# A change to a kernel

A Trainium2 kernel in raw Bass. Each change is traced through the code before it is run; then its result is given, and at the end why.

## The inputs

From the reference program:

~~~python
kernel_name = 'mk_sandwich_d2_jaxref_r8_7ec8b8'
~~~

The reference program's inputs, by name, type and shape:

~~~text
L0_attn_x: float32 [16, 256, 128]
L0_attn_in_proj_w: float32 [128, 512]
L0_attn_conv_w: float32 [256, 4]
L0_attn_conv_b: float32 [256]
L0_attn_x_proj_w: float32 [256, 40]
L0_attn_dt_proj_w: float32 [8, 256]
L0_attn_dt_proj_b: float32 [256]
L0_attn_A_log: float32 [256, 16]
L0_attn_D_param: float32 [256]
L0_attn_out_proj_w: float32 [256, 128]
L0_ffn_wq: float32 [128, 128]
L0_ffn_bq: float32 [128]
L0_ffn_wk: float32 [128, 128]
L0_ffn_bk: float32 [128]
L0_ffn_wv: float32 [128, 128]
L0_ffn_bv: float32 [128]
L0_ffn_wo: float32 [128, 128]
L0_ffn_bo: float32 [128]
L0_ffn_ln1_g: float32 [128]
L0_ffn_ln1_b: float32 [128]
L0_ffn_ln2_g: float32 [128]
L0_ffn_ln2_b: float32 [128]
L0_ffn_wr: float32 [128, 8]
L0_ffn_w1: float32 [8, 128, 512]
L0_ffn_b1: float32 [8, 512]
L0_ffn_w2: float32 [8, 512, 128]
L0_ffn_b2: float32 [8, 128]
L1_attn_W_qkv: float32 [128, 384]
L1_attn_b_qkv: float32 [384]
L1_attn_W_out: float32 [128, 128]
L1_attn_b_out: float32 [128]
L1_ffn_wqkv: float32 [2, 128, 1536]
L1_ffn_q_scale: float32 [2, 64]
L1_ffn_k_scale: float32 [2, 64]
L1_ffn_wo: float32 [2, 512, 128]
L1_ffn_ln_g: float32 [2, 128]
L1_ffn_ln_b: float32 [2, 128]
L1_ffn_w1: float32 [2, 128, 682]
L1_ffn_b1: float32 [2, 682]
L1_ffn_w2: float32 [2, 341, 128]
L1_ffn_b2: float32 [2, 128]
~~~

## The kernel

This version passes the check below. Parts that the changes do not touch are left out, as marked.

~~~python
from contextlib import ExitStack
import numpy as np
import concourse.bass as bass
from concourse import mybir
F32 = mybir.dt.float32
BF16 = mybir.dt.bfloat16
ALU = mybir.AluOpType
ACT = mybir.ActivationFunctionType
AX = mybir.AxisListType
P = 128
NB, T, C = 16, 256, 128
NTOK = NB * T
EPS = 1e-5
def at_least(eng, sem, value):
    if not isinstance(value, int) or value > 0:
        eng.wait_ge(sem, value)
class Steps:
    def __init__(self, eng, sem, per=0):
        self.eng, self.sem, self.per, self.n, self.base = eng, sem, per, 0, 0
# ... lines 20 to 32 left out
    def sb(self, name, shape, dt=F32):
        return self.ctx.enter_context(self.nc.sbuf_tensor(f"{self.tag}_{name}", shape, dt))
    def ps(self, name, shape=(P, 512), dt=F32):
        return self.ctx.enter_context(self.nc.psum_tensor(f"{self.tag}_ps_{name}", list(shape), dt))
    def sem(self, name):
        self.sems.append(self.ctx.enter_context(self.nc.semaphore(f"{self.tag}_{name}")))
        return self.sems[-1]
# ... lines 40 to 49 left out
def layout_mamba(a):
    xp = a["L0_attn_x_proj_w"].reshape(2, P, 40).transpose(1, 0, 2)
    bc = xp[:, :, 8:40]
    sel = np.zeros((96, 32, P), np.float32)
    for k in range(96):
        sel[k, k % 32] = 1.0
    return {
        "ident": np.eye(P, dtype=np.float32),
        "conv_rep": rows(a["L0_attn_conv_w"]),
        "conv_b_col": columns(a["L0_attn_conv_b"]),
        "xp_w": np.ascontiguousarray(np.concatenate([bc, bc, bc, xp[:, :, 0:8]], axis=2)),
        "dt_b_col": columns(a["L0_attn_dt_proj_b"]),
        "A_col": np.ascontiguousarray(a["L0_attn_A_log"].reshape(2, P, 16).transpose(1, 0, 2)),
        "D_col": columns(a["L0_attn_D_param"]),
        "out_w": np.ascontiguousarray(a["L0_attn_out_proj_w"].reshape(2, P, C).transpose(1, 0, 2)),
        "sel": sel.astype(mybir.dt.np(BF16)),
        "sel8": np.ascontiguousarray(sel[:, 0:8, :]).astype(mybir.dt.np(BF16)),
    }
def pad_heads(v, fill=0.0):
    v = v.reshape(v.shape[:-1] + (4, 4, 8))
    out = np.zeros(v.shape[:-1] + (32,), np.float32)
    out[..., :8] = v
    out[..., 8] = fill
# ... lines 73 to 79 stand in the diff
        "bk_pad": np.ascontiguousarray(pad_heads(a["L0_ffn_bk"], fill=1.0).T),
        "bv_row": rows(a["L0_ffn_bv"]),
        "bo_row": rows(a["L0_ffn_bo"]),
        "ln1_g_col": columns(a["L0_ffn_ln1_g"]),
        "ln1_b_col": columns(a["L0_ffn_ln1_b"]),
        "ln2_g_col": columns(a["L0_ffn_ln2_g"]),
        "ln2_b_col": columns(a["L0_ffn_ln2_b"]),
    }
def layout_experts(a):
    fresh = np.ones((P, 16, NTOK // P), np.float32)
    fresh[:, :, 0] = 0.0
    return {
        "upto": np.triu(np.ones((P, P), np.float32)),
        "ones": np.ones((P, P), np.float32),
        "order": np.ascontiguousarray(np.broadcast_to(8.0 - np.arange(8, dtype=np.float32), (P, 8))),
# ... lines 95 to 97 left out
        "b1": np.ascontiguousarray(a["L0_ffn_b1"].reshape(8, 4, P).transpose(2, 0, 1)),
    }
def layout_windows(a):
    bq, wo = a["L1_attn_b_qkv"], a["L1_attn_W_out"].reshape(4, 4, 8, C)
    wide = np.zeros((4, 4, 8, 4, 4, C), np.float32)
    for t in range(4):
        wide[:, t, :, :, t, :] = wo.transpose(0, 2, 1, 3)
    off = np.full((P, 4, P), -1e30, np.float32)
# ... lines 106 to 114 left out
def rotary_tables():
    f = np.float32
    half = np.arange(0, 64, 2, dtype=f)
    inv = (f(1.0) / f(10000.0) ** (half / f(64))).astype(f)
    t = np.arange(T, dtype=f)
# ... lines 120 to 127 left out
def layout_local(a):
    i, j = np.arange(P)[:, None], np.arange(192)[None, :]
    band = np.where((j >= i) & (j <= i + 64), 0.0, -1e30).astype(np.float32)
    down = np.zeros((P, P), np.float32)
    down[np.arange(P - 1), np.arange(1, P)] = 1.0
    carry = np.zeros((P, P), np.float32)
    carry[P - 1, 0] = 1.0
    out = {
        "identb": np.eye(P, dtype=np.float32).astype(mybir.dt.np(BF16)),
# ... lines 137 to 142 left out
    for n in range(2):
        qs, ks = a["L1_ffn_q_scale"][n], a["L1_ffn_k_scale"][n]
        row = np.stack([v for s in (qs, ks) for v in (s, np.concatenate([s[32:], s[:32]]))])
        w1 = np.zeros((P, 2, 384), np.float32)
        w1[:, :, :hid] = a["L1_ffn_w1"][n].reshape(P, 2, hid)
        b1 = np.zeros((2, 384), np.float32)
        b1[:, :hid] = a["L1_ffn_b1"][n].reshape(2, hid)
        w2 = np.zeros((384, C), np.float32)
        w2[:hid] = a["L1_ffn_w2"][n]
        out |= {
# ... lines 153 to 157 left out
            f"b1p_{n}": np.ascontiguousarray(b1.reshape(6, P).T),
# ... lines 159 to 163 left out
def phase_mamba(nc, w, x_dram, x1_dram):
    NG, GT, NCH, SQ = 8, 512, 4, 2
    NS, H, KC = 16, 2, 4
# ... lines 167 to 169 left out
    with ExitStack() as ctx:
# ... lines 171 to 213 left out
        on = m.sb("on", [P, NCH, C])
# ... lines 215 to 220 left out
        w_in = m.sem("w_in")
# ... lines 222 to 234 left out
        with nc.Block() as block:
            @block.sync
            def _(sp):
                for dst, src in ((ident[:, :], w["ident"]), (in_w[:, :], w["L0_attn_in_proj_w"]),
# ... lines 239 to 244 left out
                    sp.dma_start(dst, src).then_inc(w_in, 16)
# ... lines 246 to 260 left out
            def _(pool):
# ... lines 262 to 268 left out
                def step(g, p, s):
# ... lines 270 to 274 left out
                    b2 = bsb[s % 4][:, :].unsqueeze(1).to_broadcast([P, H, GT])
                    nc.gpsimd.tensor_tensor(bu[s % 4][:, :, :], dtu[p][:, :, :], b2, ALU.mult).then_inc(bu_rd, 1)
# ... lines 277 to 291 left out
            def _(pe):
# ... lines 293 to 358 left out
                def body(g, p, first=False, last=False):
                    for s in range(NS):
                        if s + B_AHEAD + 1 < NS:
                            b_row(g, p, s + B_AHEAD + 1)
                        elif not last:
# ... lines 364 to 403 left out
            def _(act):
                act.wait_ge(w_in, 16 * NW)
                nc.scalar.activation(a_neg[:, :, :], a_neg[:, :, :], ACT.Exp).then_inc(a_exp, 1)
                own = Steps(act, act_step, per=3)
# ... lines 408 to 429 left out
                def softplus(g, p):
                    own.turn(g)
                    for h in range(H):
                        act.wait_ge(dt_mm, 2 * g + h + 1)
                        own.mark(nc.scalar.activation(e_abs[:, h, :], pr[h][:, :], ACT.Abs, bias=dt_b[:, h:h + 1]))
                    own.settle()
                    own.mark(nc.scalar.activation(e_abs[:, :, :], e_abs[:, :, :], ACT.Exp, scale=-1.0))
                    own.settle()
# ... lines 438 to 451 left out
                def body(g, p, first=False, last=False):
                    for s in range(NS):
                        if s + B_AHEAD < NS:
                            b_copy(g, p, s + B_AHEAD)
                        elif not last:
                            b_copy(g + 1, 1 - p, s + B_AHEAD - NS)
                        for h in range(H):
                            if s + AHEAD < NS:
                                decay(g, p, s + AHEAD, h)
                            elif not last:
# ... lines 462 to 489 left out
            def _(dve):
# ... lines 491 to 496 left out
                dve.wait_ge(w_in, 16 * NW)
# ... lines 498 to 552 left out
                def times_c(g, p, s):
# ... lines 554 to 557 left out
                    c2 = c_ps[:, :].unsqueeze(1).to_broadcast([P, H, GT])
# ... lines 559 to 626 left out
def phase_attention(nc, w, x1_dram, xa_dram, h2T_dram, logit_dram):
    NH, HD, G, J, HP = 16, 8, 4, 4, 32
    NCH = T // P
    PIECES, LEAD = 4, 4
    with ExitStack() as ctx:
        m = Arena(nc, ctx, "a")
        ident = m.sb("ident", [P, P])
        wq, wk = m.sb("wq", [P, G, P]), m.sb("wk", [P, G, P])
        bq, bk = m.sb("bq", [P, G]), m.sb("bk", [P, G])
        wv, wo = m.sb("wv", [P, C]), m.sb("wo", [P, C])
        bv, bo = m.sb("bv", [P, C]), m.sb("bo", [P, C])
        wr = m.sb("wr", [P, 8])
        g1, b1, g2, b2 = (m.sb(n, [P, 1]) for n in ("g1", "b1", "g2", "b2"))
        mhalf = m.sb("mhalf", [P, NCH])
        xn = m.sb("xn", [P, NB * NCH, C])
        stat, mv = m.sb("stat", [P, NCH, 6]), m.sb("mv", [P, NCH, 2])
        ve, rstd = m.sb("ve", [P, NCH]), m.sb("rstd", [P, NCH])
        ve2, rstd2 = m.sb("ve2", [P, NCH]), m.sb("rstd2", [P, NCH])
# ... lines 645 to 652 stand in the diff
        oT = m.sb("oT", [P, G, T])
        rsum = m.sb("rsum", [P, NCH, NH])
        o = m.sb("o", [P, NCH, NH, HD])
        oT2 = m.sb("oT2", [P, T])
        ob = m.sb("ob", [P, NCH, C])
        xa = [m.sb(f"xa{i}", [P, NCH, C]) for i in range(2)]
        stat2, mv2 = m.sb("stat2", [P, NCH, 6]), m.sb("mv2", [P, NCH, 2])
        ve3, rstd3 = m.sb("ve3", [P, NCH]), m.sb("rstd3", [P, NCH])
        h2n = m.sb("h2n", [P, NCH, C])
        h2T = [m.sb(f"h2T{i}", [P, T]) for i in range(2)]
        logit = m.sb("logit", [P, NB * NCH, 8])
        s1 = m.ps("s1", (P, J, T))
        s2 = m.ps("s2", (P, J, T))
        o_ps = m.ps("o_ps", (P, G, T))
        ms = m.ps("ms", (P, G, T))
        half = [ms[:, 2 * i:2 * i + 2, :] for i in range(2)]
        flat = [h.rearrange("p a t -> p (a t)") for h in half]
        w_in, scaled, w_ready = m.sem("w_in"), m.sem("scaled"), m.sem("w_ready")
        x_in = [m.sem(f"x_in{i}") for i in range(PIECES)]
        ln_step, out_step = m.sem("ln_step"), m.sem("out_step")
# ... lines 673 to 678 stand in the diff
        var3_rd, rstd3_rd, h2_rd, h2_mm, h2_sb = (m.sem(n) for n in ("var3_rd", "rstd3_rd", "h2_rd", "h2_mm", "h2_sb"))
        lg_mm, lg_rd = m.sem("lg_mm"), m.sem("lg_rd")
        xa_out = [m.sem(f"xa_out{i}") for i in range(2)]
        h2_out = [m.sem(f"h2_out{i}") for i in range(2)]
        lg_out = m.sem("lg_out")
        xav = xa_dram.rearrange("(b c p) n -> b p c n", c=NCH, p=P)
        with nc.Block() as block:
            @block.sync
            def _(sp):
                n = NB * NCH // PIECES
                xv = x1_dram.rearrange("(i c p) n -> i p c n", c=n, p=P)
# ... lines 690 to 696 stand in the diff
                    sp.dma_start(xn[:, i * n:(i + 1) * n, :], xv[i]).then_inc(x_in[i], 16)
                def store(b, p):
                    sp.wait_ge(xa_rd, b + 1)
                    sp.dma_start(xav[b], xa[p][:, :, :]).then_inc(xa_out[p], 16)
                    sp.wait_ge(h2_sb, b + 1)
                    sp.dma_start(h2T_dram[:, bass.ds(b * T, T)], h2T[p][:, :]).then_inc(h2_out[p], 16)
                with sp.Fori(0, NB // 2) as k:
                    store(2 * k, 0)
                    store(2 * k + 1, 1)
                sp.wait_ge(lg_rd, NB)
                sp.dma_start(logit_dram, logit[:, :, :]).then_inc(lg_out, 16)
                for p in range(2):
                    sp.wait_ge(xa_out[p], 16 * NB // 2)
# ... lines 710 to 731 left out
            def _(pe):
# ... lines 733 to 735 left out
                    at_least(pe, h2_sb, b - 2)
                    for c in range(NCH):
                        last = pe.transpose(flat[1][:, c * P:(c + 1) * P], hn[:, c, :], ident[:, :])
                    last.then_inc(hT_mm, 1)
                def queries(b):
                    pe.wait_ge(hT_sb, b + 1)
                    at_least(pe, m_sb, G * (b - 1) + 2)
                    for g in range(G):
                        last = pe.matmul(ms[:, g, :], wq[:, g, :], hT[:, :], start=True, stop=True)
                    last.then_inc(q_mm, 1)
                def keys(b):
                    pe.wait_ge(q_sb, G * (b + 1))
                    for g in range(G):
# ... lines 749 to 781 stand in the diff
                    if t == 0:
                        pe.wait_ge(v_sb, b + 1)
                        at_least(pe, oT_sb, b)
                    for j in range(J):
                        last = pe.matmul(o_ps[HP * j:HP * j + HP, g, :], v[p][:, c, J * g + j, :], pt[t % 2][:, j, :],
                                         start=(c == 0), stop=(c == NCH - 1), skip_group_check=True)
                    last.then_inc(pv_mm, 1)
                def turn_heads(b):
                    pe.wait_ge(oT_sb, b + 1)
                    for c in range(NCH):
                        for g in range(G):
                            last = pe.transpose(flat[c][:, g * P:(g + 1) * P], oT[:, g, c * P:(c + 1) * P], ident[:, :])
                    last.then_inc(oq_mm, 1)
                def turn_out(b):
# ... lines 796 to 803 left out
                        last = pe.matmul(flat[1][:, c * P:(c + 1) * P], oT2[:, c * P:(c + 1) * P], wo[:, :],
                                         start=True, stop=True)
                    last.then_inc(wo_mm, 1)
                def h2_transposed(b):
                    pe.wait_ge(h2_rd, b + 1)
                    for c in range(NCH):
                        last = pe.transpose(flat[1][:, c * P:(c + 1) * P], h2n[:, c, :], ident[:, :])
                    last.then_inc(h2_mm, 1)
                def router(b, p):
                    pe.wait_ge(h2_sb, b + 1)
                    for c in range(NCH):
                        last = pe.matmul(flat[0][:, c * 8:(c + 1) * 8], h2T[p][:, c * P:(c + 1) * P], wr[:, :],
                                         start=True, stop=True)
                    last.then_inc(lg_mm, 1)
# ... lines 818 to 832 stand in the diff
                            if last < 2:
                                queries(b + 1)
                        if t == 1 and last < 2:
                            keys(b + 1)
                        if t == 2:
                            if last < 2:
                                values(b + 1)
                                pe.wait_ge(v_sb, b + 2)
                            maxima(b, 2)
                        if t == 3 and not first:
                            pe.wait_ge(m_sb, G * b + 3)
                            turn_heads(b - 1)
                        if t == 4:
                            at_least(pe, o_rd, b)
                            maxima(b, 3)
                            if not first:
                                pe.wait_ge(m_sb, G * (b + 1))
# ... lines 850 to 852 left out
                        if t == 6:
                            if last < 2:
                                at_least(pe, o2_sb, b)
                                maxima(b + 1, 0)
                            if not first:
                                h2_transposed(b - 1)
                        if t == 7:
                            if not first:
                                if last < 2:
                                    pe.wait_ge(m_sb, G * (b + 1) + 1)
                                router(b - 1, q)
                            if last < 1:
                                ln_transposed(b + 2)
                ln_transposed(0)
                queries(0)
# ... lines 868 to 874 stand in the diff
                body(0, 0, first=True)
                body(1, 1)
                with pe.Fori(1, NB // 2 - 1) as k:
                    body(2 * k, 0)
                    body(2 * k + 1, 1)
                body(NB - 2, 0, last=1)
                body(NB - 1, 1, last=2)
                weigh(NB - 1, 1, 7)
                pe.wait_ge(lg_rd, NB - 1)
                turn_heads(NB - 1)
                turn_out(NB - 1)
                project(NB - 1)
                h2_transposed(NB - 1)
                router(NB - 1, 1)
            @block.scalar
            def _(act):
                act.wait_ge(w_ready, 1)
                def ln_affine(b):
                    act.wait_ge(hT_mm, b + 1)
                    at_least(act, v_mm, b)
                    nc.scalar.activation(hT[:, :], flat[1][:, 0:T], ACT.Identity, bias=b1[:, 0:1],
                                         scale=g1[:, 0:1]).then_inc(hT_sb, 1)
                def q_bias(b, p):
                    act.wait_ge(q_mm, b + 1)
                    at_least(act, s2_mm, 8 * (b - 1))
                    for g in range(G):
                        nc.scalar.activation(qT[p][:, g, :], ms[:, g, :], ACT.Identity, bias=bq[:, g:g + 1]).then_inc(q_sb, 1)
                def exps(b, t):
                    act.wait_ge(s2_mm, 8 * b + t + 1)
                    at_least(act, pv_mm, 8 * b + t - 1)
                    nc.scalar.activation(pt[t % 2][:, :, :], s2[:, :, :], ACT.Exp).then_inc(exp_rd, 1)
# ... lines 906 to 913 left out
                def h2_affine(b, p, stored):
# ... lines 915 to 917 left out
                    nc.scalar.activation(h2T[p][:, :], flat[1][:, 0:T], ACT.Identity, bias=b2[:, 0:1],
                                         scale=g2[:, 0:1]).then_inc(h2_sb, 1)
# ... lines 920 to 943 left out
                    turns(k)
                with act.Fori(2, NB // 2 - 1) as k:
                    turns(k)
                body(NB - 2, 0, last=1)
                body(NB - 1, 1, last=2)
                heads_out(NB - 1)
                out_copy(NB - 1)
                h2_affine(NB - 1, 1, 8 * (NB - 2))
            @block.vector
            def _(dve):
                ln = Steps(dve, ln_step, per=2 * NCH + 4)
                out = Steps(dve, out_step, per=2 * NCH + 2)
                dve.memset(mhalf[:, :], -0.5)
# ... lines 957 to 963 stand in the diff
                dve.wait_ge(scaled, 1)
                for i in range(2):
                    ins = dve.memset(v[i][:, :, :, HD:HD + 1], 1.0)
                ins.then_inc(w_ready, 1)
                dve.wait_ge(w_ready, 1)
                def stats(b):
                    ln.turn(b)
                    for c in range(NCH):
                        ln.mark(dve.bn_stats(stat[:, c, :], xn[:, bass.ds(b * NCH + c, 1), :].rearrange("p o n -> p (o n)")))
                    ln.settle(apart=True)
                    for c in range(NCH):
                        ln.mark(dve.bn_aggr(mv[:, c, :], stat[:, c, :]))
                    ln.settle()
# ... lines 977 to 980 left out
                    ln.mark(dve.tensor_tensor(ve2[:, :], ve2[:, :], mv[:, :, 1], ALU.mult))
                    ln.settle()
                    dve.tensor_scalar(ve2[:, :], ve2[:, :], EPS, None, ALU.add).then_inc(var2_rd, 1)
                    for c in range(NCH):
                        row = xn[:, bass.ds(b * NCH + c, 1), :].rearrange("p o n -> p (o n)")
                        ln.mark(dve.tensor_scalar(row, row, mv[:, c, 0:1], rstd[:, c:c + 1], ALU.subtract, ALU.mult))
                    ln.settle()
                    dve.wait_ge(rstd2_rd, b + 1)
                    at_least(dve, hT_mm, b)
                    for c in range(NCH):
                        row = xn[:, bass.ds(b * NCH + c, 1), :].rearrange("p o n -> p (o n)")
                        ins = dve.tensor_scalar(hn[:, c, :], row, rstd2[:, c:c + 1], None, ALU.mult)
                    ins.then_inc(hn_rd, 1)
# ... lines 994 to 1002 stand in the diff
                    src = flat[0][:, 0:T].rearrange("p (c h d) -> p c h d", c=NCH, h=NH)
                    for c in range(NCH):
                        ins = dve.tensor_tensor(v[p][:, c, :, 0:HD], src[:, c, :, :],
                                                bv[:, :].rearrange("p (h d) -> p h d", h=NH), ALU.add)
                    ins.then_inc(v_sb, 1)
                def row_max(b, t):
                    g, c = t // NCH, t % NCH
                    dve.wait_ge(s1_mm, 8 * b + t + 1)
                    at_least(dve, m_mm, G * (b - 1) + g + 1)
                    dst = mpad[:, c, g, :].rearrange("p (j r) -> p j r", r=HP)[:, :, HD]
                    dve.tensor_reduce(dst, s1[:, :, :], AX.X, ALU.max, negate=True).then_inc(max_rd, 1)
                def put_max(b, p, g):
                    dve.wait_ge(m_mm, G * b + g + 1)
                    dve.tensor_tensor(qT[p][:, g, :], qT[p][:, g, :], flat[0][:, 0:T], ALU.add).then_inc(m_sb, 1)
                def normalise(b):
# ... lines 1018 to 1020 left out
                    for c in range(NCH):
                        src = flat[c].rearrange("p (h r) -> p h r", r=HP)
                        out.mark(dve.reciprocal(rsum[:, c, :], src[:, :, HD]))
                    out.settle()
                    for c in range(NCH):
                        src = flat[c].rearrange("p (h r) -> p h r", r=HP)
                        ins = dve.tensor_tensor(o[:, c, :, :], src[:, :, 0:HD],
                                                rsum[:, c, :].unsqueeze(2).to_broadcast([P, NH, HD]), ALU.mult)
                    ins.then_inc(o_rd, 1)
                def residual(b, p, stored):
# ... lines 1031 to 1033 left out
                    out.mark(dve.tensor_tensor(ob[:, :, :], src, bo[:, :].unsqueeze(1).to_broadcast([P, NCH, C]), ALU.add))
# ... lines 1035 to 1056 left out
                def body(b, p, first=False, last=0):
                    q = 1 - p
                    for t in range(8):
                        if t < 8 - LEAD:
                            row_max(b, t + LEAD)
                        elif last < 2:
                            row_max(b + 1, t + LEAD - 8)
# ... lines 1064 to 1091 left out
                for t in range(LEAD):
# ... lines 1093 to 1113 left out
def phase_experts(nc, w, x1_dram, xa_dram, h2T_dram, logit_dram, x2_dram):
    NE, FD, NF, CAP = 8, 512, 4, NTOK // 4
    NG, GT, NCH = 8, 512, 4
# ... lines 1117 to 1120 left out
    with ExitStack() as ctx:
# ... lines 1122 to 1124 left out
        ones = m.sb("ones", [P, P])
# ... lines 1126 to 1129 left out
        b1 = m.sb("b1", [P, NE, NF])
        b2 = m.sb("b2", [NE, C])
# ... lines 1132 to 1157 left out
        gb_ps, ms = m.ps("gb"), m.ps("ms")
        l_in, w_in, mh = m.sem("l_in"), m.sem("w_in"), m.sem("mh")
# ... lines 1160 to 1169 left out
        with nc.Block() as block:
            @block.sync
            def _(sp):
                sp.dma_start(lg[:, :, :], logit_dram).then_inc(l_in, 16)
                for dst, name in ((ident, "ident"), (upto, "upto"), (ones, "ones"), (order, "order"),
                                  (fresh, "fresh"), (w1, "w1"), (w2, "w2"), (b1, "b1"), (b2, "L0_ffn_b2"), (sel, "sel8")):
                    sp.dma_start(dst[:], w[name]).then_inc(w_in, 16)
# ... lines 1177 to 1198 left out
            def _(pe):
                pe.wait_ge(w_in, 16 * NW)
# ... lines 1201 to 1203 left out
                pe.matmul(h_ps[1][:, :], ones[:, :], flat, start=True, stop=True).then_inc(cum_mm, 1)
# ... lines 1205 to 1237 left out
                def bias(g):
                    at_least(pe, r_rd, g - 1)
                    pe.matmul(ms[:, :], b2[:, :], gT[:, bass.ds(g * GT, GT)], start=True, stop=True).then_inc(b2_mm, 1)
                def turn_back(g, p):
                    pe.wait_ge(acc_rd, NE * (g + 1))
                    for c in range(NCH):
                        last = pe.transpose(ms[:, c * P:(c + 1) * P], acc[p][:, c * P:(c + 1) * P], ident[:, :])
                    last.then_inc(r_mm, 1)
                def body(g, p, first=False):
                    for e in range(NE):
# ... lines 1248 to 1250 left out
                        for f in range(NF):
# ... lines 1252 to 1254 left out
                            elif not first:
# ... lines 1256 to 1268 left out
            def _(act):
# ... lines 1270 to 1275 left out
                def relu(g, e, f):
# ... lines 1277 to 1280 left out
                    nc.scalar.activation(hr[e % 2][:, f, :], h_ps[f][:, :], ACT.Relu, bias=b1[:, e, f:f + 1]).then_inc(relu_a, 1)
# ... lines 1282 to 1295 left out
            def _(dve):
                own = Steps(dve, route)
                def do(ins):
                    own.mark(ins)
                    own.settle()
                def wide(a):
                    return a.unsqueeze(2).to_broadcast([P, NC, NE])
# ... lines 1303 to 1311 left out
                dve.wait_ge(w_in, 16 * NW)
                def choose(src, k):
                    do(dve.tensor_reduce(top[:, :], src[:, :, :], AX.X, ALU.max))
                    do(dve.tensor_tensor(val[:, :, :], src[:, :, :], wide(top[:, :]), ALU.is_equal))
                    do(dve.tensor_tensor(val[:, :, :], val[:, :, :], order[:, :].unsqueeze(1).to_broadcast([P, NC, NE]), ALU.mult))
# ... lines 1317 to 1331 left out
                do(dve.tensor_tensor(tot[:, 1, :, :], tot[:, 1, :, :],
                                     run[:, 0, :, NC - 1:NC].to_broadcast([P, NE, NC]), ALU.add))
# ... lines 1334 to 1341 left out
                do(dve.tensor_scalar(top[:, :], top[:, :], float(np.finfo(np.float32).eps), None, ALU.max))
# ... lines 1343 to 1347 left out
                for g in range(NG):
                    cols = slice(g * GT, (g + 1) * GT)
# ... lines 1350 to 1357 left out
                def relu3(g, e):
# ... lines 1359 to 1361 left out
                    dve.tensor_scalar(hr[e % 2][:, 3, :], h_ps[3][:, :], b1[:, e, 3:4], 0.0, ALU.add, ALU.max).then_inc(relu_v, 1)
                def combine(g, p, e):
# ... lines 1364 to 1369 left out
                    if e == 0:
                        dve.wait_ge(b2_mm, g + 1)
                        at_least(dve, r_mm, g - 1)
                        dve.tensor_tensor(acc[p][:, :], yw[:, :], ms[:, :], ALU.add).then_inc(acc_rd, 1)
# ... lines 1374 to 1378 left out
                def finish(g, p):
# ... lines 1380 to 1382 left out
                    dve.tensor_tensor(r[:, :, :], ms[:, :].rearrange("p (c n) -> p c n", c=NCH), ag[p][:, :, :], ALU.add).then_inc(r_rd, 1)
# ... lines 1384 to 1399 left out
                def body(g, p, first=False):
                    for e in range(NE):
# ... lines 1402 to 1404 left out
                        elif not first:
# ... lines 1406 to 1426 left out
def phase_windows(nc, w, x2_dram, x3_dram, r_dram):
    NT, TAIL, HD = 18, WTOK - P, 8
    NG, SQ, NCH = NB // 2, 2, 4
# ... lines 1430 to 1432 left out
    with ExitStack() as ctx:
# ... lines 1434 to 1446 left out
        at = m.sb("at", [P, 4, 4, P])
        aT = [m.sb(f"aT{i}", [P, 4, P]) for i in range(4)]
        on, oT = m.sb("on", [P, SQ * NWIN, WIN]), m.sb("oT", [P, 4, SQ * NWIN, HD])
# ... lines 1450 to 1459 left out
        w_in, x_in, w_rd, own_s, ln_s = m.sem("w_in"), [m.sem(f"x_in{i}") for i in range(3)], m.sem("w_rd"), m.sem("own_s"), m.sem("ln_s")
# ... lines 1461 to 1472 left out
        with nc.Block() as block:
            @block.sync
            def _(sp):
# ... lines 1476 to 1479 left out
                sp.dma_start(ident[:], w["ident"]).then_inc(w_in, 16)
                for k in (1, 2):
                    for b in tiles_of(k):
                        sp.dma_start(xt[:, b, :], x_seq[b, 0:P, :]).then_inc(x_in[k], 16)
                    if k == 1:
                        for dst, name in ((wqkv, "L1_attn_W_qkv"), (bqk, "bqk_row"), (bv, "bv_col"), (identb, "identb"),
                                          (off, "off_heads"), (wx, "wout_wide"), (bo, "bout_row")):
                            sp.dma_start(dst[:], w[name]).then_inc(w_in, 16)
# ... lines 1488 to 1515 left out
            def _(pe):
# ... lines 1517 to 1524 left out
                def values(n):
                    b0, b1 = 3 * n, min(3 * n + 3, NB)
                    bank = (o_ps, y_ps)[n % 2]
                    pe.wait_ge(xT_sb, min(6, 2 * ((b1 - 1 - 4) // 6 + 2)) if b1 > 4 else 2)
                    at_least(pe, v_sb, n - 1)
                    pe.matmul(bank[:, 0:(b1 - b0) * WTOK], wqkv[:, 2 * C:3 * C], xT[:, b0:b1, :].rearrange("p b t -> p (b t)"),
# ... lines 1531 to 1538 left out
                def scores(g):
                    if g == 0:
                        pe.wait_ge(qk_sb, NB)
                    at_least(pe, ex_rd, 16 * g)
                    for i in range(4):
                        pe.matmul(s_ps[i][:, :], identb[:, :], off[:, :], start=True, stop=False, skip_group_check=True)
                    for j in range(4):
                        b, tl = SQ * g + j // 2, j % 2
                        for i in range(4):
                            rows_ = slice(WIN * i, WIN * (i + 1))
                            last = pe.matmul(s_ps[i][:, j * P:(j + 1) * P], qk[rows_, b, tl, 0:C], qk[rows_, b, tl, C:2 * C],
                                             start=False, stop=True, skip_group_check=True)
                    last.then_inc(s_mm, 1)
# ... lines 1552 to 1558 left out
                def weigh(g, i):
                    n = 4 * g + i
                    pe.wait_ge(aT_sb, n + 1)
                    if i == 0:
                        at_least(pe, on_rd, g)
                        if g == 0:
                            pe.wait_ge(v_sb, 6)
                    for j in range(4):
                        win = 2 * i + j % 2
                        k = NWIN * (j // 2) + win
                        last = pe.matmul(o_ps[:, k * WIN:(k + 1) * WIN], aT[i][:, j, :],
                                         vT[:, SQ * g + j // 2, HOP * win:HOP * win + WIN], start=True, stop=True)
                    last.then_inc(pv_mm, 1)
# ... lines 1572 to 1592 left out
                scores(0)
                for g in range(NG):
                    for i in range(4):
                        turn_a(g, i)
                        if i > 0:
                            weigh(g, i - 1)
                    if g + 1 < NG:
                        scores(g + 1)
                    weigh(g, 3)
# ... lines 1602 to 1605 left out
            def _(act):
# ... lines 1607 to 1615 left out
                def copy_v(n):
                    b0, b1 = 3 * n, min(3 * n + 3, NB)
                    act.wait_ge(v_mm, n + 1)
                    nc.scalar.activation(vT[:, b0:b1, :].rearrange("p b t -> p (b t)"), (o_ps, y_ps)[n % 2][:, 0:(b1 - b0) * WTOK],
# ... lines 1620 to 1650 left out
            def _(dve):
                own = Steps(dve, own_s)
                ln = Steps(dve, ln_s)
                dve.memset(mhalf[:, :], -0.5)
                dve.wait_ge(w_in, 16 * NW)
                scale = float(HD) ** -0.5
                own.mark(dve.tensor_scalar(wqkv[:, 0:C], wqkv[:, 0:C], scale, None, ALU.mult))
                own.mark(dve.tensor_scalar(bqk[:, 0:C], bqk[:, 0:C], scale, None, ALU.mult))
                own.settle()
# ... lines 1660 to 1674 left out
                def bias(b):
                    dve.wait_ge(qk_mm, b + 1)
                    dve.tensor_tensor(qk[:, b, :, :], s_ps[b % 4][:, :].rearrange("p (i n) -> p i n", i=2),
                                      bqk[:, :].unsqueeze(1).to_broadcast([P, 2, 2 * C]), ALU.add).then_inc(qk_sb, 1)
                def maxima(g, i):
                    dve.wait_ge(s_mm, g + 1)
                    at_least(dve, ex_rd, 16 * g)
                    dve.tensor_reduce(nb[:, :, 2 * i:2 * i + 2], s_ps[i][:, :].rearrange("p (s l k) -> p s l k", s=2, l=2),
                                      AX.X, ALU.max, negate=True).then_inc(nb_rd, 1)
                def divide(g):
# ... lines 1685 to 1690 left out
                    dve.tensor_tensor(on[:, :, :], o_ps[:, :].rearrange("p (k t) -> p k t", t=WIN),
                                      ri[:, :, :].rearrange("p s k -> p (s k)").unsqueeze(2).to_broadcast([P, SQ * NWIN, WIN]),
# ... lines 1693 to 1708 left out
                def take(g):
                    dve.wait_ge(y_mm, g + 1)
                    at_least(dve, yn_rd, g)
                    dve.tensor_tensor(y[:, :, :], y_ps[:, :].rearrange("p (c n) -> p c n", c=NCH),
                                      bo[:, :].unsqueeze(1).to_broadcast([P, NCH, C]), ALU.add).then_inc(y_rd, 1)
# ... lines 1714 to 1733 left out
                for g in range(NG + 2):
                    if g < NG:
                        for i in range(4):
                            maxima(g, i)
# ... lines 1738 to 1748 left out
def phase_local_attention(nc, w, layer, r_dram, out_dram):
    NH, HD, NP, NCH = 8, 64, 4, 2
# ... lines 1751 to 1755 left out
    with ExitStack() as ctx:
# ... lines 1757 to 1771 left out
        qT = [m.sb(f"qT{i}", [P, NP, T]) for i in range(2)]
        kT = [m.sb(f"kT{i}", [P, 2, NP, T]) for i in range(2)]
# ... lines 1774 to 1786 left out
        w_in, w_rd, top_s = m.sem("w_in"), m.sem("w_rd"), m.sem("top_s")
# ... lines 1788 to 1795 left out
        with nc.Block() as block:
            @block.sync
            def _(sp):
                for b in range(4):
                    sp.dma_start(rt[b][:, :, :], rv[b]).then_inc(r_in[b], 16)
                    if b == 0:
                        for dst, src in ((ident, w["ident"]), (identb, w["identb"]), (mask, w["band"]),
                                         (wqkv, wv_("wqkv")), (wo, wv_("wo")), (tab, w["rotary"]),
                                         (scale_row, wv_("qk_scale"))):
                            sp.dma_start(dst[:], src).then_inc(w_in, 16)
# ... lines 1806 to 1818 left out
            def _(pool):
                pool.wait_ge(w_rd, 1)
                def rotate(b, c):
# ... lines 1822 to 1830 left out
                    nc.gpsimd.tensor_tensor(kn[:, :, :], c3[:, 1, :, :], rinv[:, NH:].unsqueeze(2).to_broadcast([P, NH, HD]),
# ... lines 1832 to 1839 left out
            def _(pe):
# ... lines 1841 to 1868 left out
                def scores(b, p, u):
                    c, j = u // NP, u % NP
                    n = U * b + u
                    if j == 0:
                        pe.wait_ge(qkT_sb, 3 * (NCH * b + c + 1))
                    at_least(pe, ex_rd, 2 * (n - 1))
                    k0 = 0 if c == 0 else P - HD
                    nk = P if c == 0 else 192
                    for h in range(2):
                        dst = s_ps[u % 2][:, h * 192:h * 192 + nk]
                        pe.matmul(dst, identb[:, :], mask[:, 192 - nk:], start=True, stop=False)
                        last = pe.matmul(dst, qT[p][:, j, c * P:(c + 1) * P], kT[p][:, h, j, k0:k0 + nk], start=False, stop=True)
                    last.then_inc(s_mm, 1)
# ... lines 1882 to 1892 left out
                def weigh(b, p, u):
                    c, j = u // NP, u % NP
                    n = U * b + u
                    pe.wait_ge(pT_sb, n + 1)
                    if j == 0:
                        at_least(pe, oT_sb, NCH * b + c)
                        if c == 0:
                            pe.wait_ge(v_sb, NCH * (b + 1))
                    for h in range(2):
                        dst = o_ps[h * HD:(h + 1) * HD, j * P:(j + 1) * P]
                        cols = slice((2 * j + h) * HD, (2 * j + h + 1) * HD)
                        last = pe.matmul(dst, v[p][:, c, cols], pT[u % 2][:, h, :], start=True, stop=(c == 0), skip_group_check=True)
                        if c == 1:
                            last = pe.matmul(dst, v[p][:, 0, cols], pT[u % 2][:, 2 + h, :], start=False, stop=True, skip_group_check=True)
                    last.then_inc(pv_mm, 1)
# ... lines 1908 to 1913 left out
                def lagged(b, p, u, lag, first, do):
                    if u >= lag:
                        do(b, p, u - lag)
                    elif not first:
                        do(b - 1, 1 - p, u - lag + U)
                def body(b, p, i, first=False, last=0):
                    for u in range(U):
                        scores(b, p, u)
                        lagged(b, p, u, 2, first, transpose_p)
                        lagged(b, p, u, 3, first, weigh)
# ... lines 1924 to 1943 left out
                        if u == 7:
                            if last == 0:
                                pe.wait_ge(hT_sb, 2 * (b + 3))
                            elif last == 1:
# ... lines 1948 to 1969 left out
                weigh(NB - 1, 1, U - 3)
                transpose_p(NB - 1, 1, U - 1)
                weigh(NB - 1, 1, U - 2)
                weigh(NB - 1, 1, U - 1)
# ... lines 1974 to 1976 left out
            def _(act):
# ... lines 1978 to 1994 left out
                def qk_copy(b, p, c):
# ... lines 1996 to 1999 left out
                    cols = slice(c * P, (c + 1) * P)
                    for h in range(2):
                        rows_ = slice(h * HD, (h + 1) * HD)
                        nc.scalar.copy(kT[p][rows_, h, :, cols],
                                       qk_ps[rows_, 1, :].rearrange("p (j t) -> p j t", j=NP)).then_inc(qkT_sb, 1)
                    nc.scalar.copy(qT[p][:, :, cols], qk_ps[:, 0, :].rearrange("p (j t) -> p j t", j=NP)).then_inc(qkT_sb, 1)
# ... lines 2006 to 2028 left out
                def body(b, p, first=False, last=0):
                    q = 1 - p
                    for u in range(U):
                        if u >= 2:
                            p_copy(b, u - 2)
                        elif not first:
# ... lines 2035 to 2071 left out
            def _(dve):
                own = Steps(dve, pn_s, per=0)
                dve.memset(mhalf[:, :], -0.5)
                dve.memset(hT[:, 0:1], 0.0)
                for i in range(2):
                    dve.memset(kT[i][:, :, :, :], 0.0)
                    dve.memset(pn[i][:, :, 0:HD], 0.0)
                dve.wait_ge(w_in, 16 * NW)
# ... lines 2080 to 2083 left out
                def rotary(b, c):
# ... lines 2085 to 2088 left out
                    def table(i, d0, d1):
                        return tab[:, c, :, i, d0:d1].unsqueeze(2).to_broadcast([P, 2, NH, d1 - d0])
# ... lines 2091 to 2107 left out
                def maxima(b, p, u):
                    c, j = u // NP, u % NP
                    n = U * b + u
                    dve.wait_ge(s_mm, n + 1)
                    nk = P if c == 0 else 192
                    if u == 0:
                        dve.wait_ge(qs_rd, NCH * (b + 1))
                    src = s_ps[u % 2][:, 0:384].rearrange("p (h k) -> p h k", h=2)[:, :, 0:nk]
                    at_least(dve, nb_rd, n)
                    dve.tensor_reduce(top[:, :], src, AX.X, ALU.max, negate=True).then_inc(top_s, 1)
                    dve.wait_ge(top_s, n + 1)
                    at_least(dve, ex_rd, 2 * (n - 1))
                    dve.tensor_tensor(nbias[:, u % 2, :], top[:, :], qs[p][:, c, 2 * j:2 * j + 2], ALU.mult).then_inc(nb_rd, 1)
# ... lines 2121 to 2125 left out
                    at_least(dve, pn_rd, n)
                    dve.reciprocal(ri[:, :], rs[:, u % 2, :]).then_inc(pn_s, 1)
                    dve.wait_ge(pn_s, n + 1)
                    at_least(dve, pT_mm, n - 1)
                    for h in range(2):
                        ins = dve.tensor_scalar(pn[u % 2][:, h, 256 - nk:256], pe_[u % 2][:, h, 0:nk], ri[:, h:h + 1], None, ALU.mult)
                    ins.then_inc(pn_rd, 1)
                def residual(b, p, i, c):
                    n = NCH * b + c
                    dve.wait_ge(wo_mm, n + 1)
                    if c == 0:
                        at_least(dve, r_out[p], 8 * (b - p))
                    dve.tensor_tensor(ro[p][:, c, :], a_ps[:, 0:C], rt[i][:, c, :], ALU.add).then_inc(ro_rd, 1)
# ... lines 2139 to 2149 stand in the diff
                            residual(b - 1, q, (i - 1) % 4, 1)
                        if u in (0, 4) and last < 2:
                            rotary(b + 1, u // 4)
                        if u in (1, 5) and last < 2:
                            square_sums(b + 1, u // 4)
                        if u in (3, 7) and last < 2:
                            q_scale(b + 1, q, u // 4)
                for c in range(NCH):
                    rotary(0, c)
                    square_sums(0, c)
                    q_scale(0, 0, c)
                body(0, 0, 0, first=True)
                body(1, 1, 1)
# ... lines 2163 to 2175 left out
def phase_local_ffn(nc, w, layer, r_dram, out_dram, x_dram=None):
    NG, NCH, GT, NF = 8, 4, 512, 3
# ... lines 2178 to 2182 left out
    with ExitStack() as ctx:
# ... lines 2184 to 2186 left out
        b1, b2 = m.sb("b1", [P, 2 * NF]), m.sb("b2", [P, C])
# ... lines 2188 to 2201 left out
        on = m.sb("on", [P, NCH, C])
# ... lines 2203 to 2205 left out
        w_in, w_rd = m.sem("w_in"), m.sem("w_rd")
# ... lines 2207 to 2212 left out
        with nc.Block() as block:
            @block.sync
            def _(sp):
# ... lines 2216 to 2221 left out
                for dst, src in ((ident, w["ident"]), (down, w["down"]), (carry, w["carry"]), (w1, wv_("w1p")),
                                 (w2, wv_("w2p")), (b1, wv_("b1p")), (b2, wv_("b2_row")), (lg, wv_("ln_g_col")),
                                 (lb, wv_("ln_b_col"))):
                    sp.dma_start(dst[:], src).then_inc(w_in, 16)
# ... lines 2226 to 2251 left out
            def _(pe):
                pe.wait_ge(w_in, 16 * (NW - 1))
# ... lines 2254 to 2305 left out
            def _(act):
# ... lines 2307 to 2316 left out
                def gelu(g, p, f):
                    act.wait_ge(h_mm, 2 * NF * g + 2 * f + 1)
                    at_least(act, hid_rd, NF * (g - 2) + f + 1)
                    nc.scalar.activation(gl[p][:, f, :], h_ps[(p + f) % 2][:, :], ACT.Gelu, bias=b1[:, NF + f:NF + f + 1]).then_inc(gl_rd, 1)
# ... lines 2321 to 2338 left out
            def _(dve):
# ... lines 2340 to 2342 left out
                dve.wait_ge(w_in, 16 * (NW - 1))
# ... lines 2344 to 2359 left out
                def gated(g, p, f):
# ... lines 2361 to 2363 left out
                    dve.scalar_tensor_tensor(hid[p][:, f, :], h_ps[2 + (p + f) % 2][:, :], b1[:, f:f + 1], gl[p][:, f, :],
                                             ALU.add, ALU.mult).then_inc(hid_rd, 1)
                def finish(g, p):
                    end.turn(g)
                    dve.wait_ge(o_mm, g + 1)
                    dve.tensor_tensor(ob[:, :, :], o_ps[:, :].rearrange("p (c n) -> p c n", c=NCH),
                                      b2[:, :].unsqueeze(1).to_broadcast([P, NCH, C]), ALU.add).then_inc(ob_rd, 1)
# ... lines 2371 to 2427 left out
def kernel(**inputs):
# ... lines 2429 to 2436 left out
    w = {name: nc.dram_tensor(f"in_{name}", a.shape, mybir.dt.from_np(a.dtype), kind="ExternalInput").ap()
# ... lines 2438 to 2442 left out
~~~

## The check

Each version is built for the chip and then run in the instruction-level simulator with its race detector on. The run must end, and the outputs must be finite and agree with the reference within bounds. A version can fail by a data race, a semaphore race, a deadlock, NaN or inf, wrong values, a read of memory that it has not written, or a refusal by the build. The simulator fills memory that was never written with NaN and refuses most reads of bytes that still belong to an earlier tile. The race detector takes semaphore waits and drains, with what follows from them, as order. Queue order serves between TensorE's matmuls and transposes, except in the row-tile case below; on another engine it does not order a compute instruction's write after an earlier compute instruction's read, whatever the distance. It also counts as data races, when nothing orders them, two engines on one PSUM bank and 32-partition quadrant, reads included; two matmuls from different row tiles of one tiling mode into one bank and quadrant; and two Pool instructions in which different Q7 cores both read or both write the same 16 partitions, the cores being counted from each operand's start partition. A wait on an engine's compute instruction covers its earlier compute instructions. Most reads of SBUF or PSUM bytes last written under another tensor's name are refused, padding included.

## Change 1, to the kernel above

~~~diff
--- before.py
+++ after.py
@@ -73,7 +73,6 @@
     return np.ascontiguousarray(out.reshape(v.shape[:-2] + (P,)))
 def layout_attention(a):
     return {
-        "own_rows": np.kron(np.eye(4, dtype=np.float32), np.ones((32, 1), np.float32)),
         "wq_pad": pad_heads(a["L0_ffn_wq"]),
         "wk_pad": pad_heads(a["L0_ffn_wk"]),
         "bq_pad": np.ascontiguousarray(pad_heads(a["L0_ffn_bq"]).T),
@@ -645,8 +644,7 @@
         hn = m.sb("hn", [P, NCH, C])
         hT = m.sb("hT", [P, T])
         qT = [m.sb(f"qT{i}", [P, G, T]) for i in range(2)]
-        kT = [m.sb(f"kT{i}", [P, G, J, T]) for i in range(2)]
-        own = m.sb("own", [P, J])
+        kT = [m.sb(f"kT{i}", [P, G, T]) for i in range(2)]
         v = [m.sb(f"v{i}", [P, NCH, NH, HP]) for i in range(2)]
         mpad = m.sb("mpad", [P, NCH, G, P])
         pt = [m.sb(f"pt{i}", [P, J, T]) for i in range(2)]
@@ -673,6 +671,7 @@
         var_rd, rstd_rd, var2_rd, rstd2_rd = m.sem("var_rd"), m.sem("rstd_rd"), m.sem("var2_rd"), m.sem("rstd2_rd")
         hn_rd, hT_mm, hT_sb = m.sem("hn_rd"), m.sem("hT_mm"), m.sem("hT_sb")
         q_mm, q_sb, k_mm, k_sb, v_mm, v_sb = (m.sem(n) for n in ("q_mm", "q_sb", "k_mm", "k_sb", "v_mm", "v_sb"))
+        pair_mm = m.sem("pair_mm")
         s1_mm, max_rd, m_mm, m_sb = m.sem("s1_mm"), m.sem("max_rd"), m.sem("m_mm"), m.sem("m_sb")
         s2_mm, exp_rd, pv_mm, oT_sb = m.sem("s2_mm"), m.sem("exp_rd"), m.sem("pv_mm"), m.sem("oT_sb")
         oq_mm, o_rd, o2_mm, o2_sb, wo_mm, xa_rd = (m.sem(n) for n in ("oq_mm", "o_rd", "o2_mm", "o2_sb", "wo_mm", "xa_rd"))
@@ -690,7 +689,7 @@
                 sp.dma_start(xn[:, 0:n, :], xv[0]).then_inc(x_in[0], 16)
                 loads = ((ident, "ident"), (wq, "wq_pad"), (wk, "wk_pad"), (bq, "bq_pad"), (bk, "bk_pad"),
                          (wv, "L0_ffn_wv"), (wo, "L0_ffn_wo"), (bv, "bv_row"), (bo, "bo_row"), (wr, "L0_ffn_wr"),
-                         (own, "own_rows"), (g1, "ln1_g_col"), (b1, "ln1_b_col"), (g2, "ln2_g_col"), (b2, "ln2_b_col"))
+                         (g1, "ln1_g_col"), (b1, "ln1_b_col"), (g2, "ln2_g_col"), (b2, "ln2_b_col"))
                 for dst, name in loads:
                     sp.dma_start(dst[:], w[name]).then_inc(w_in, 16)
                 for i in range(1, PIECES):
@@ -749,33 +748,57 @@
                         last = pe.matmul(ms[:, g, :], wk[:, g, :], hT[:, :], start=True, stop=True)
                     last.then_inc(k_mm, 1)
                 def values(b):
-                    pe.wait_ge(k_sb, G * (b + 1))
+                    pe.wait_ge(k_sb, b + 1)
                     for c in range(NCH):
                         last = pe.matmul(flat[0][:, c * P:(c + 1) * P], hT[:, c * P:(c + 1) * P], wv[:, :],
                                          start=True, stop=True)
                     last.then_inc(v_mm, 1)
-                def scores1(b, p, t):
+                def s1_pair(p, t, js):
                     g, c = t // NCH, t % NCH
+                    for j in js:
+                        r = slice(HP * j, HP * j + HP)
+                        last = pe.matmul(s1[:, j, :], qT[p][r, g, c * P:(c + 1) * P], kT[p][r, g, :], start=True, stop=True)
+                    return last
+                def s2_pair(p, t, js):
+                    g, c = t // NCH, t % NCH
+                    for j in js:
+                        r = slice(HP * j, HP * j + HP)
+                        last = pe.matmul(s2[:, j, :], kT[p][r, g, c * P:(c + 1) * P], qT[p][r, g, :], start=True, stop=True)
+                    return last
+                def wait_s1(b, t):
                     if t == 0:
-                        pe.wait_ge(k_sb, G * (b + 1))
+                        pe.wait_ge(k_sb, b + 1)
                     at_least(pe, max_rd, 8 * b + t)
-                    for j in range(J):
-                        last = pe.matmul(s1[:, j, :], qT[p][:, g, c * P:(c + 1) * P], kT[p][:, g, j, :], start=True, stop=True)
-                    last.then_inc(s1_mm, 1)
+                def wait_s2(b, t):
+                    if t % NCH == 0:
+                        pe.wait_ge(m_sb, G * b + t // NCH + 1)
+                    at_least(pe, exp_rd, 8 * b + t)
+                def scores(b, p, t, b1, p1, t1, between):
+                    wait_s2(b, t)
+                    wait_s1(b1, t1)
+                    s1_pair(p1, t1, (0, 2))
+                    s2_pair(p, t, (1, 3)).then_inc(pair_mm, 1)
+                    between()
+                    pe.wait_ge(pair_mm, LEAD + 8 * b + t + 1)
+                    s1_pair(p1, t1, (1, 3)).then_inc(s1_mm, 1)
+                    s2_pair(p, t, (0, 2)).then_inc(s2_mm, 1)
+                def first_scores(t):
+                    wait_s1(0, t)
+                    s1_pair(0, t, (0, 2)).then_inc(pair_mm, 1)
+                    pe.wait_ge(pair_mm, t + 1)
+                    s1_pair(0, t, (1, 3)).then_inc(s1_mm, 1)
+                def last_scores(b, p, t, between):
+                    wait_s2(b, t)
+                    s2_pair(p, t, (1, 3)).then_inc(pair_mm, 1)
+                    between()
+                    pe.wait_ge(pair_mm, LEAD + 8 * b + t + 1)
+                    s2_pair(p, t, (0, 2)).then_inc(s2_mm, 1)
                 def maxima(b, g):
                     pe.wait_ge(max_rd, 8 * b + 2 * g + 2)
                     at_least(pe, m_sb, G * b + g)
                     for c in range(NCH):
                         last = pe.transpose(flat[0][:, c * P:(c + 1) * P], mpad[:, c, g, :], ident[:, :])
                     last.then_inc(m_mm, 1)
-                def scores2(b, p, t):
-                    g, c = t // NCH, t % NCH
-                    if c == 0:
-                        pe.wait_ge(m_sb, G * b + g + 1)
-                    at_least(pe, exp_rd, 8 * b + t)
-                    for j in range(J):
-                        last = pe.matmul(s2[:, j, :], kT[p][:, g, j, c * P:(c + 1) * P], qT[p][:, g, :], start=True, stop=True)
-                    last.then_inc(s2_mm, 1)
                 def weigh(b, p, t):
                     g, c = t // NCH, t % NCH
                     pe.wait_ge(exp_rd, 8 * b + t + 1)
@@ -818,15 +841,17 @@
                 def body(b, p, first=False, last=0):
                     q = 1 - p
                     for t in range(8):
-                        scores2(b, p, t)
-                        if t > 0:
-                            weigh(b, p, t - 1)
-                        elif not first:
-                            weigh(b - 1, q, 7)
+                        def between():
+                            if t > 0:
+                                weigh(b, p, t - 1)
+                            elif not first:
+                                weigh(b - 1, q, 7)
                         if t < 8 - LEAD:
-                            scores1(b, p, t + LEAD)
+                            scores(b, p, t, b, p, t + LEAD, between)
                         elif last < 2:
-                            scores1(b + 1, q, t + LEAD - 8)
+                            scores(b, p, t, b + 1, q, t + LEAD - 8, between)
+                        else:
+                            last_scores(b, p, t, between)
                         if t == 0:
                             at_least(pe, lg_rd, b - 1)
                             maxima(b, 1)
@@ -868,7 +893,7 @@
                 keys(0)
                 values(0)
                 for t in range(LEAD):
-                    scores1(0, 0, t)
+                    first_scores(t)
                 pe.wait_ge(v_sb, 1)
                 maxima(0, 0)
                 ln_transposed(1)
@@ -957,7 +982,7 @@
                 dve.memset(mpad[:, :, :, :], 0.0)
                 for i in range(2):
                     dve.memset(v[i][:, :, :, :], 0.0)
-                dve.wait_ge(w_in, 16 * 15)
+                dve.wait_ge(w_in, 16 * 14)
                 s = float(HD) ** -0.5
                 dve.tensor_scalar(wq[:, :, :], wq[:, :, :], s, None, ALU.mult)
                 dve.tensor_scalar(bq[:, :], bq[:, :], s, None, ALU.mult).then_inc(scaled, 1)
@@ -994,9 +1019,7 @@
                 def k_bias(b, p):
                     dve.wait_ge(k_mm, b + 1)
                     at_least(dve, s2_mm, 8 * (b - 1))
-                    for g in range(G):
-                        dve.scalar_tensor_tensor(kT[p][:, g, :, :], ms[:, g, :].unsqueeze(1).to_broadcast([P, J, T]), bk[:, g:g + 1],
-                                                 own[:, :].unsqueeze(2).to_broadcast([P, J, T]), ALU.add, ALU.mult).then_inc(k_sb, 1)
+                    dve.tensor_tensor(kT[p][:, :, :], ms[:, :, :], bk[:, :].unsqueeze(2).to_broadcast([P, G, T]), ALU.add).then_inc(k_sb, 1)
                 def v_bias(b, p):
                     dve.wait_ge(v_mm, b + 1)
                     at_least(dve, pv_mm, 8 * (b - 1))
@@ -2139,11 +2162,11 @@
                 def body(b, p, i, first=False, last=0):
                     q = 1 - p
                     for u in range(U):
+                        maxima(b, p, u)
                         if u > 0:
                             divide(b, u - 1)
                         elif not first:
                             divide(b - 1, U - 1)
-                        maxima(b, p, u)
                         if u == 0 and not first:
                             residual(b - 1, q, (i - 1) % 4, 0)
                         if u == 3 and not first:
~~~

### Trace

1. The hunks in order.
- `own_rows` leaves the host layout.
- `kT` shrinks from [P, G, J, T] to [P, G, T]; `own` goes.
- New semaphore `pair_mm`.
- The load list drops `own`, so `w_in` gets 14 loads.
- PE: `values` waits `k_sb >= b + 1`; `scores1`/`scores2` become K=32 row-tile matmuls into `s1` and `s2`, issued in pairs split by `pair_mm`.
- PE `body`: s1 and s2 are merged in `scores`, with `weigh` between the halves.
- Prologue: `first_scores(t)`.
- DVE waits `w_in >= 16 * 14`.
- `k_bias` becomes one `tensor_tensor` with one `k_sb` increment.
- `phase_local_attention` DVE body: `maxima(b, p, u)` moves ahead of `divide`.

2. Load count. ident, wq, wk, bq, bk, wv, wo, bv, bo, wr, g1, b1, g2, b2 make 14, total 224 = 16 * 14. The printed ACT block starts on `w_ready`. The PE and Pool openings (lines 710 to 735) are left out.

3. `k_bias`. `ms[:, :, :]` is [128, 4, 256] fp32 in PSUM over two banks, the only PSUM input; `bk` is SBUF, broadcast to [P, G, T]; the output is SBUF. All start at partition 0. `k_sb` rises once per sequence, and both printed waits (`values`, `wait_s1` at t == 0) use b + 1. All of `kT[p]` is written before either read.

4. Arithmetic. Before, a K=128 product against `kT` masked by `own` kept only rows 32j to 32j+31. Now both operands are sliced to `r = slice(HP * j, HP * j + HP)`, start partitions 0, 32, 64, 96, equal for both operands. Row 32j+8 of `kT` holds 1.0 from `bk_pad` (fill=1.0, weights zero), and row 32j+8 of `qT` takes the negated maximum in `put_max`; both lie inside the slice. The Trainium skill, "TensorE: Matmul & The Clock Gate", gives these four start partitions as the row tile positions. The sums are the same terms.

5. Banks. `s1[:, j, :]` is 256 fp32 = 1 KiB, so j = 0, 1 share bank A of `s1` and j = 2, 3 share bank B; `s2` likewise has banks C and D. The Trainium skill, "PSUM — Partial Sum Buffer", forbids different row tiles in one bank at the same time. First half of `scores`: s1 j0 (A, row 0), s1 j2 (B, row 64), s2 j1 (C, row 32), s2 j3 (D, row 96): four banks. Second half: s1 j1 (A), s1 j3 (B), s2 j0 (C), s2 j2 (D). Is each second-half matmul ordered after the first-half one in its bank? The line `pe.wait_ge(pair_mm, LEAD + 8 * b + t + 1)` stands between, and the increment sits on s2 j3, the last of the half; a wait on an engine's compute instruction covers its earlier compute instructions.

6. `pair_mm` values. `first_scores` t = 0..3 raise it to 1..4 with waits 1..4. Body b = 0, t = 0: value 5, wait 4+0+0+1 = 5. b = 7, t = 3: 4+56+4 = 64, wait 64. b = 15, t = 7 (`last_scores`): 132, wait 132. Each wait equals the count issued so far, so only the latest increment can meet it.

7. Second half against the next trip's first half. Trip t wrote s1 j1 into bank A; trip t+1 writes s1 j0. `wait_s1` has `at_least(pe, max_rd, 8 * b + t)`: for s1 index n it waits for row_max n-1, which waited `s1_mm >= n`, raised on s1 j3 of index n-1, covering j1. For s2, `exp_rd >= 8b+t` follows exps of index n-1, which waited `s2_mm >= n`, raised on s2 j2 after j0. At index 0 there is no predecessor. The same waits keep DVE and ACT readers off the banks. `start=True` on the second matmul clears bits, not data, and nothing accumulates in these banks.

8. `weigh` uses K=128 column tiles into `o_ps`, other banks. Its wait `exp_rd >= 8b+t` (index t-1, plus 1) is already met by `wait_s2`. At t = 1, `weigh(b, p, 0)` waits `v_sb >= b+1` and `oT_sb >= b`, now ahead of the `s2_mm` increment for index 8b+1 and behind `wait_s1` for index 8b+5. `v_sb >= b+1` was awaited by PE at t == 2 of the previous body. `oT_sb >= b` comes from ACT `heads_out(b-1)`; its place in the ACT body (lines 906 to 943) is left out.

9. New coupling: s2 of trip t now stands behind `wait_s1(b1, t1)`, that is `max_rd >= 8b+t+4`. DVE body trip t-1 begins with row_max of index 8b+t+3, which needs only s1 of PE trip t-1 and `m_mm >= G*(b-1)+g+1`. To reach it DVE must finish its trip t-2 work, which answers PE work of trips up to t-2 or thereabouts; the order inside DVE lines 1064 to 1091 is left out. In the old order the same `max_rd` wait came within the same PE trip, after s2 only. The printed DVE waits on `s2_mm` are `8 * (b - 1)`, a whole sequence back. At t = 4, `k_sb >= b+2` follows `keys(b+1)` of t == 1, and `values(b+1)` already waited it at t == 2. No cycle shows in the printed lines.

10. `qT` hazards. `put_max(b, p, g)` writes `qT[p][:, g, :]` after `m_mm`, which follows `max_rd >= 8b+2g+2`, hence both s1 reads of group g. `q_bias` and `k_bias` overwrite after `s2_mm >= 8(b-1)`, whose increment is on the final score matmul of the trip. s1 of sequence b+1 reads `qT[q]` at t = 4, after `keys` waited `q_sb >= G*(b+2)`.

11. Local attention reorder. `maxima(n)` waits `s_mm >= n+1`; PE `scores(n)` needs `ex_rd >= 2(n-1)` and precedes `transpose_p(n-2)`, which depends on divide(n-2). New DVE order: maxima(n), divide(n-1), maxima(n+1). maxima(n+1) needs scores(n+1), behind transpose_p(n-2), served by divide(n-2), done earlier. divide(n-1) waits `pT_mm >= n-2`, transpose_p(n-3), issued after scores(n-1). No cycle there. At u == 4, scores waits `qkT_sb >= 3*(2b+2)`, for chunk 1 of the same sequence, prepared in the previous body; those PE lines are left out. `top` is guarded by `nb_rd >= n` and `top_s`; `nbias[:, u % 2]` by `ex_rd >= 2(n-1)`; `ri` by `pn_rd >= n` and `pn_s`. maxima and divide share no printed buffer. Does `rs[:, u % 2]` suffer, since exps(n) may now start before divide(n-1)? They use opposite slots. Exps(n+1) writes the slot of divide(n-1); it depends on `nb_rd` from maxima(n+1), which follows divide(n-1) on DVE, so a wait on it covers that read. The final divide in the epilogue is unchanged.

12. Weighing. No fault follows from the printed lines. The riskiest new access is the second-half row-tile matmul into a bank shared with another row tile, closed by `pe.wait_ge(pair_mm, LEAD + 8 * b + t + 1)` and across trips by the `max_rd` and `exp_rd` waits. The remaining risks are a cycle through the unprinted ACT or DVE bodies, then an unprinted stale wait. The forecast is a pass.

Verdict before the run: it passes the check (chance of passing: 77 in 100).

### Result

The version passed the check. It also gave the right result on a Trainium2 chip.

## Why change 1 passed

A near version failed with a data race:

~~~text
PsumBankConflict: PSUM bank conflict (core 0): PE WRITE(a_ps_s1) and the earlier PE WRITE(a_ps_s1) both use PSUM bank 0, partitions 0-31, and nothing orders them: the earlier instruction is PE instruction #769 and engine PE is only synchronized with PE instructions through #766. PSUM collision: two Tensor Engine matmuls from different row tiles (stationary operands at SBUF partitions 0 and 32, tiling mode 32x128) write the same PSUM bank quadrant (partitions 0-127 and 0-127) without ordering. The PE array runs different row tiles of one tiling mode concurrently; on trn2 this is NRT error 1004 (PSUM_COLLISION) at 4 or more fp32 columns per matmul and silently wrong sums at 1-2 columns.
[cut]
~~~

From that version to this one (the hunks that bear on the fault; one other is left out):

~~~diff
--- before.py
+++ after.py
@@ -774,9 +774,11 @@
                         pe.wait_ge(m_sb, G * b + t // NCH + 1)
                     at_least(pe, exp_rd, 8 * b + t)
-                def scores(b, p, t, b1, p1, t1):
+                def scores(b, p, t, b1, p1, t1, between):
                     wait_s2(b, t)
                     wait_s1(b1, t1)
                     s1_pair(p1, t1, (0, 2))
-                    s2_pair(p, t, (1, 3))
+                    s2_pair(p, t, (1, 3)).then_inc(pair_mm, 1)
+                    between()
+                    pe.wait_ge(pair_mm, LEAD + 8 * b + t + 1)
                     s1_pair(p1, t1, (1, 3)).then_inc(s1_mm, 1)
                     s2_pair(p, t, (0, 2)).then_inc(s2_mm, 1)
@@ -786,8 +788,9 @@
                     pe.wait_ge(pair_mm, t + 1)
                     s1_pair(0, t, (1, 3)).then_inc(s1_mm, 1)
-                def last_scores(b, p, t):
+                def last_scores(b, p, t, between):
                     wait_s2(b, t)
                     s2_pair(p, t, (1, 3)).then_inc(pair_mm, 1)
-                    pe.wait_ge(pair_mm, t + 1)
+                    between()
+                    pe.wait_ge(pair_mm, LEAD + 8 * b + t + 1)
                     s2_pair(p, t, (0, 2)).then_inc(s2_mm, 1)
                 def maxima(b, g):
~~~

The change turns the score matmuls into K=32 row tiles through `r = slice(HP * j, HP * j + HP)`. Each `s1[:, j, :]` is 256 fp32, 1 KiB, so j = 0 and j = 1 share one 2 KiB bank while their operands start at partitions 0 and 32. The Trainium skill, "PSUM — Partial Sum Buffer", states the deciding rule: different row tiles may not use one bank at the same time, and software must order them. The message agrees.

In the near version `scores` issued `s1_pair(p1, t1, (0, 2))`, `s2_pair(p, t, (1, 3))` and `s1_pair(p1, t1, (1, 3))` with no wait. The message names `a_ps_s1`, bank 0, stationary operands at partitions 0 and 32: j = 0 against j = 1, likely in `scores`, since `first_scores` already waited on `pair_mm`.

The passing version adds `.then_inc(pair_mm, 1)` on the last matmul of the first half and `pe.wait_ge(pair_mm, LEAD + 8 * b + t + 1)` before the second. `first_scores` leaves 4, so the waits run 5 to 132, each equal to the increments issued so far; `last_scores` takes the same count. Across trips `max_rd` and `exp_rd` order the banks. The old K=128 matmuls were one tile, where queue order served.

The trace in hindsight. The forecast was right. Step 5 decided it: it paired j = 0, 1 in one bank and closed the conflict with the `pair_mm` wait, the pair the near version's message names. Steps 6 and 7 confirmed the counts (5, 64, 132) and the order across trips. One clause of step 9 is inexact: in the old order the `max_rd` wait came after s2 and `weigh`, not "after s2 only"; Steps 2, 8, 9 and 11 rested on left-out lines, and step 9's "trips up to t-2 or thereabouts" was a guess. Step 11's ordering of exps(n+1) after divide(n-1) assumed an unprinted wait on `nb_rd`. The completed run shows no deadlock from the moved `weigh` or the reordered `maxima`, and no stale `w_in` or `k_sb` wait that hangs; the chip run gave the right result.

To carry over. When a K=128 matmul is cut into row tiles by slicing operand partitions, list which outputs share a 2 KiB PSUM bank and 32-partition quadrant, and check that a semaphore wait, with its running count recomputed over prologue, body and tail, or an explicit drain separates every two row tiles of one tiling mode writing one bank and quadrant.
